# Inverse norms of q and k moved from a Pool power to a ScalarE logarithm and exponential with one VectorE Newton step, and all q/k scaling gathered on Pool

A Trainium2 kernel in raw Bass, reviewed for correctness before it was run.

## The reference

~~~python
import numpy as np
import jax
import jax.numpy as jnp
def _softmax(x, axis=-1):
    return jax.nn.softmax(x, axis=axis)
def _gelu(x):
    return jax.nn.gelu(x, approximate=True)
def _silu(x):
    return jax.nn.silu(x)
def _sigmoid(x):
    return jax.nn.sigmoid(x)
def _layernorm(x, axis=-1, eps=1e-05):
    m = jnp.mean(x, axis=axis, keepdims=True)
    v = jnp.var(x, axis=axis, keepdims=True)
    return (x - m) / jnp.sqrt(v + eps)
def _scatter_add(tgt, idx, src, axis=0):
    return tgt.at[idx].add(src)
def _segment_sum(src, seg, n):
    return jax.ops.segment_sum(src, seg, n)
kernel_name = 'mk_prb_d1_jaxref_r8_a0e742'
def setup_inputs(seed: int=0):
    np.random.seed(seed)
    _w = jnp.asarray
    def _L0_attn_setup():
        import math
        import jax, jax.numpy as jnp
        import numpy as np
        D, DK, DV = (128, 128, 128)
        B, S = (4, 256)
        key = jax.random.key(seed)
        ks = jax.random.split(key, 4)
        std_qk = math.sqrt(2.0 / (D + DK))
        std_v = math.sqrt(2.0 / (D + DV))
        return {'X': jax.random.normal(ks[0], (B, S, D), dtype=jnp.float32), 'W_q': jax.random.normal(ks[1], (D, DK), dtype=jnp.float32) * std_qk, 'W_k': jax.random.normal(ks[2], (D, DK), dtype=jnp.float32) * std_qk, 'W_v': jax.random.normal(ks[3], (D, DV), dtype=jnp.float32) * std_v, 'b_q': jnp.zeros((DK,), dtype=jnp.float32), 'b_k': jnp.zeros((DK,), dtype=jnp.float32), 'b_v': jnp.zeros((DV,), dtype=jnp.float32)}
    _L0_attn_in = _L0_attn_setup()
    def _L0_ffn_setup():
        import jax, jax.numpy as jnp
        import numpy as np
        DIM = 128
        DEPTH = 6
        HEADS = 16
        DIM_HEAD = 64
        WINDOW = 32
        INNER = HEADS * DIM_HEAD
        DIM_INNER = int(DIM * 4 * 2 / 3)
        QK_SCALE = 8.0
        def shift_tokens(t):
            a, s = jnp.split(t, 2, -1)
            s = jnp.pad(s, ((0, 0), (1, 0), (0, 0)))[:, :-1]
            return jnp.concatenate([a, s], -1)
        def l2norm(t):
            return t / jnp.maximum(jnp.linalg.norm(t, axis=-1, keepdims=True), 1e-12)
        def rotate_half(x):
            x1, x2 = jnp.split(x, 2, -1)
            return jnp.concatenate([-x2, x1], -1)
        def rotary_tables(n):
            half = jnp.arange(0, DIM_HEAD, 2, dtype=jnp.float32)
            inv_freq = 1.0 / 10000.0 ** (half / DIM_HEAD)
            t = jnp.arange(n, dtype=jnp.float32)
            freqs = t[:, None] * inv_freq[None, :]
            freqs = jnp.concatenate([freqs, freqs], -1)
            base_scale = (half + 0.4 * DIM_HEAD) / (1.4 * DIM_HEAD)
            power = (t - n // 2) / (WINDOW // 2)
            scale = base_scale[None, :] ** power[:, None]
            scale = jnp.concatenate([scale, scale], -1)
            return (freqs, scale)
        def local_attention(q, k, v):
            b, h, n, d = q.shape
            w = WINDOW
            nw = n // w
            bq = q.reshape(b, h, nw, w, d)
            bk = k.reshape(b, h, nw, w, d)
            bv = v.reshape(b, h, nw, w, d)
            def look(t):
                p = jnp.pad(t, ((0, 0), (0, 0), (1, 0), (0, 0), (0, 0)))
                return jnp.concatenate([p[:, :, :nw], p[:, :, 1:]], axis=3)
            bk2, bv2 = (look(bk), look(bv))
            seq = jnp.arange(n).reshape(nw, w)
            seq_p = jnp.pad(seq, ((1, 0), (0, 0)), constant_values=-1)
            jt = jnp.concatenate([seq_p[:nw], seq_p[1:]], axis=1)
            it = seq[:, :, None]
            jb = jt[:, None, :]
            mask = (it < jb) | (it > jb + w) | (jb == -1)
            sim = jnp.einsum('bhwie,bhwje->bhwij', bq, bk2) * QK_SCALE
            sim = jnp.where(mask, -jnp.finfo(sim.dtype).max, sim)
            attn = jax.nn.softmax(sim, -1)
            out = jnp.einsum('bhwij,bhwje->bhwie', attn, bv2)
            return out.reshape(b, h, n, d)
        def attn_layer(x, Wqkv, qs, ksc, Wo):
            b, n, _ = x.shape
            qkv = x @ Wqkv
            q, k, v = jnp.split(qkv, 3, -1)
            sh = lambda t: t.reshape(b, n, HEADS, DIM_HEAD).transpose(0, 2, 1, 3)
            q, k, v = (sh(q), sh(k), sh(v))
            q = l2norm(q) * qs
            k = l2norm(k) * ksc
            freqs, scale = rotary_tables(n)
            cos, sin = (jnp.cos(freqs), jnp.sin(freqs))
            q = q * cos * scale + rotate_half(q) * sin * scale
            inv = 1.0 / scale
            k = k * cos * inv + rotate_half(k) * sin * inv
            out = local_attention(q, k, v)
            out = out.transpose(0, 2, 1, 3).reshape(b, n, INNER)
            return out @ Wo
        def ffn_layer(x, g, bln, W1, b1, W2, b2):
            mu = x.mean(-1, keepdims=True)
            var = ((x - mu) ** 2).mean(-1, keepdims=True)
            xn = (x - mu) / jnp.sqrt(var + 1e-05) * g + bln
            hg = xn @ W1 + b1
            a, gate = jnp.split(hg, 2, -1)
            return a * jax.nn.gelu(gate, approximate=False) @ W2 + b2
        key = jax.random.key(seed)
        ks = jax.random.split(key, 8)
        B, N = (2, 256)
        init = lambda k, shape: jax.random.normal(k, shape, jnp.float32) * 0.02
        return {'x': jax.random.normal(ks[0], (B, N, DIM), jnp.float32), 'Wqkv': init(ks[1], (DEPTH, DIM, 3 * INNER)), 'q_scale': jnp.ones((DEPTH, DIM_HEAD), jnp.float32), 'k_scale': jnp.ones((DEPTH, DIM_HEAD), jnp.float32), 'Wo': init(ks[2], (DEPTH, INNER, DIM)), 'ln_g': jnp.ones((DEPTH, DIM), jnp.float32), 'ln_b': jnp.zeros((DEPTH, DIM), jnp.float32), 'W1': init(ks[3], (DEPTH, DIM, 2 * DIM_INNER)), 'b1': jnp.zeros((DEPTH, 2 * DIM_INNER), jnp.float32), 'W2': init(ks[4], (DEPTH, DIM_INNER, DIM)), 'b2': jnp.zeros((DEPTH, DIM), jnp.float32)}
    _L0_ffn_in = _L0_ffn_setup()
    _d = {'L0_attn_X': _L0_attn_in['X'], 'L0_attn_W_q': _L0_attn_in['W_q'], 'L0_attn_W_k': _L0_attn_in['W_k'], 'L0_attn_W_v': _L0_attn_in['W_v'], 'L0_attn_b_q': _L0_attn_in['b_q'], 'L0_attn_b_k': _L0_attn_in['b_k'], 'L0_attn_b_v': _L0_attn_in['b_v'], 'L0_ffn_Wqkv': _L0_ffn_in['Wqkv'], 'L0_ffn_q_scale': _L0_ffn_in['q_scale'], 'L0_ffn_k_scale': _L0_ffn_in['k_scale'], 'L0_ffn_Wo': _L0_ffn_in['Wo'], 'L0_ffn_ln_g': _L0_ffn_in['ln_g'], 'L0_ffn_ln_b': _L0_ffn_in['ln_b'], 'L0_ffn_W1': _L0_ffn_in['W1'], 'L0_ffn_b1': _L0_ffn_in['b1'], 'L0_ffn_W2': _L0_ffn_in['W2'], 'L0_ffn_b2': _L0_ffn_in['b2']}
    _x0 = _d['L0_attn_X']
    _d['L0_attn_X'] = jax.random.normal(jax.random.fold_in(jax.random.key(seed), 1), (8, 256, 128), dtype=_x0.dtype)
    del _x0
    return _d
def reference(L0_attn_X, L0_attn_W_q, L0_attn_W_k, L0_attn_W_v, L0_attn_b_q, L0_attn_b_k, L0_attn_b_v, L0_ffn_Wqkv, L0_ffn_q_scale, L0_ffn_k_scale, L0_ffn_Wo, L0_ffn_ln_g, L0_ffn_ln_b, L0_ffn_W1, L0_ffn_b1, L0_ffn_W2, L0_ffn_b2):
    def _L0_attn_ref(X, W_q, W_k, W_v, b_q, b_k, b_v):
        import math
        import jax, jax.numpy as jnp
        import numpy as np
        D, DK, DV = (128, 128, 128)
        B, S = (4, 256)
        scale = 1.0 / math.sqrt(DK)
        Q = X @ W_q + b_q
        K = X @ W_k + b_k
        V = X @ W_v + b_v
        A = jnp.einsum('bsd,btd->bst', Q, K) * scale
        A = jax.nn.softmax(A, axis=2)
        return jnp.einsum('bst,btv->bsv', A, V)
    def _L0_ffn_ref(x, Wqkv, q_scale, k_scale, Wo, ln_g, ln_b, W1, b1, W2, b2):
        import jax, jax.numpy as jnp
        import numpy as np
        DIM = 128
        DEPTH = 6
        HEADS = 16
        DIM_HEAD = 64
        WINDOW = 32
        INNER = HEADS * DIM_HEAD
        DIM_INNER = int(DIM * 4 * 2 / 3)
        QK_SCALE = 8.0
        def shift_tokens(t):
            a, s = jnp.split(t, 2, -1)
            s = jnp.pad(s, ((0, 0), (1, 0), (0, 0)))[:, :-1]
            return jnp.concatenate([a, s], -1)
        def l2norm(t):
            return t / jnp.maximum(jnp.linalg.norm(t, axis=-1, keepdims=True), 1e-12)
        def rotate_half(x):
            x1, x2 = jnp.split(x, 2, -1)
            return jnp.concatenate([-x2, x1], -1)
        def rotary_tables(n):
            half = jnp.arange(0, DIM_HEAD, 2, dtype=jnp.float32)
            inv_freq = 1.0 / 10000.0 ** (half / DIM_HEAD)
            t = jnp.arange(n, dtype=jnp.float32)
            freqs = t[:, None] * inv_freq[None, :]
            freqs = jnp.concatenate([freqs, freqs], -1)
            base_scale = (half + 0.4 * DIM_HEAD) / (1.4 * DIM_HEAD)
            power = (t - n // 2) / (WINDOW // 2)
            scale = base_scale[None, :] ** power[:, None]
            scale = jnp.concatenate([scale, scale], -1)
            return (freqs, scale)
        def local_attention(q, k, v):
            b, h, n, d = q.shape
            w = WINDOW
            nw = n // w
            bq = q.reshape(b, h, nw, w, d)
            bk = k.reshape(b, h, nw, w, d)
            bv = v.reshape(b, h, nw, w, d)
            def look(t):
                p = jnp.pad(t, ((0, 0), (0, 0), (1, 0), (0, 0), (0, 0)))
                return jnp.concatenate([p[:, :, :nw], p[:, :, 1:]], axis=3)
            bk2, bv2 = (look(bk), look(bv))
            seq = jnp.arange(n).reshape(nw, w)
            seq_p = jnp.pad(seq, ((1, 0), (0, 0)), constant_values=-1)
            jt = jnp.concatenate([seq_p[:nw], seq_p[1:]], axis=1)
            it = seq[:, :, None]
            jb = jt[:, None, :]
            mask = (it < jb) | (it > jb + w) | (jb == -1)
            sim = jnp.einsum('bhwie,bhwje->bhwij', bq, bk2) * QK_SCALE
            sim = jnp.where(mask, -jnp.finfo(sim.dtype).max, sim)
            attn = jax.nn.softmax(sim, -1)
            out = jnp.einsum('bhwij,bhwje->bhwie', attn, bv2)
            return out.reshape(b, h, n, d)
        def attn_layer(x, Wqkv, qs, ksc, Wo):
            b, n, _ = x.shape
            qkv = x @ Wqkv
            q, k, v = jnp.split(qkv, 3, -1)
            sh = lambda t: t.reshape(b, n, HEADS, DIM_HEAD).transpose(0, 2, 1, 3)
            q, k, v = (sh(q), sh(k), sh(v))
            q = l2norm(q) * qs
            k = l2norm(k) * ksc
            freqs, scale = rotary_tables(n)
            cos, sin = (jnp.cos(freqs), jnp.sin(freqs))
            q = q * cos * scale + rotate_half(q) * sin * scale
            inv = 1.0 / scale
            k = k * cos * inv + rotate_half(k) * sin * inv
            out = local_attention(q, k, v)
            out = out.transpose(0, 2, 1, 3).reshape(b, n, INNER)
            return out @ Wo
        def ffn_layer(x, g, bln, W1, b1, W2, b2):
            mu = x.mean(-1, keepdims=True)
            var = ((x - mu) ** 2).mean(-1, keepdims=True)
            xn = (x - mu) / jnp.sqrt(var + 1e-05) * g + bln
            hg = xn @ W1 + b1
            a, gate = jnp.split(hg, 2, -1)
            return a * jax.nn.gelu(gate, approximate=False) @ W2 + b2
        for i in range(DEPTH):
            x = attn_layer(shift_tokens(x), Wqkv[i], q_scale[i], k_scale[i], Wo[i]) + x
            x = ffn_layer(shift_tokens(x), ln_g[i], ln_b[i], W1[i], b1[i], W2[i], b2[i]) + x
        return x
    x = L0_attn_X
    xn = _layernorm(x, axis=-1)
    x = x + _L0_attn_ref(xn, L0_attn_W_q, L0_attn_W_k, L0_attn_W_v, L0_attn_b_q, L0_attn_b_k, L0_attn_b_v) + _L0_ffn_ref(xn, L0_ffn_Wqkv, L0_ffn_q_scale, L0_ffn_k_scale, L0_ffn_Wo, L0_ffn_ln_g, L0_ffn_ln_b, L0_ffn_W1, L0_ffn_b1, L0_ffn_W2, L0_ffn_b2)
    return x
_drawn_inputs = setup_inputs
def setup_inputs(seed=0):
    import zlib
    import numpy as np
    out = dict(_drawn_inputs(seed))
    spreads = {'L0_attn_b_q': (0.0, 2.0),
     'L0_attn_b_k': (0.0, 2.0),
     'L0_attn_b_v': (0.0, 0.456),
     'L0_ffn_q_scale': (1.0, 0.6),
     'L0_ffn_k_scale': (1.0, 0.6),
     'L0_ffn_ln_g': (1.0, 0.6),
     'L0_ffn_ln_b': (0.0, 0.8),
     'L0_ffn_b1': (0.0, 0.8),
     'L0_ffn_b2': (0.0, 0.1)}
    factors = {'L0_ffn_W1': 3.654, 'L0_ffn_W2': 3.586, 'L0_attn_W_q': 2.682}
    for name, (base, spread) in spreads.items():
        noise = np.random.default_rng([zlib.crc32(name.encode()), seed]).standard_normal(out[name].shape)
        drawn = base * np.exp(spread * noise) if base else spread * noise
        out[name] = jnp.asarray(drawn.astype(out[name].dtype))
    for name, factor in factors.items():
        out[name] = (out[name] * factor).astype(out[name].dtype)
    return out
~~~

## The kernel before

This version passed the check below.

Parts that the change does not touch are left out, as marked.

~~~python
from contextlib import ExitStack
import concourse.bass as bass
import numpy as np
from concourse import mybir
F32 = mybir.dt.float32
F32R = mybir.dt.float32r
BF16 = mybir.dt.bfloat16
ALU = mybir.AluOpType
ACT = mybir.ActivationFunctionType
AX = mybir.AxisListType
P = 128
SEQS, LEN = 8, 256
TILES = LEN // P
DEPTH, HEADS, DH, WIN = 6, 16, 64, 32
INNER = HEADS * DH
HD = DH // 2
PAIRS = HEADS // 2
HID = int(P * 4 * 2 / 3)
HCH = 3
HLAST = HID - 2 * P
STEPS = DEPTH * SEQS
CH = 512
CHH = CH // DH
QKV = 3 * INNER
WLOADS = 7
WCH = QKV // CH
MASKED = -1.0e30
FIRST, LAST = 2, STEPS - 2
EPS = 1e-5
# ... lines 30 to 37 left out
def program(nc, X, Wq, Wk, Wv, bq, bk, bv, Wqkv, q_scale, k_scale, Wo, ln_g, ln_b, W1, b1, W2, b2,
            rot_base, masks, ident_f, out):
    ctx = ExitStack()
    with ctx:
        def sb(name, cols, dt=F32):
            return ctx.enter_context(nc.sbuf_tensor(name, [P, cols], dt))
        def sem(name):
            return ctx.enter_context(nc.semaphore(name))
# ... lines 46 to 59 left out
        shift = sb("shift", DEPTH)
        rbase = sb("rbase", 4 * TILES * DH)
        scales = sb("scales", 2 * DEPTH * DH)
        rtab = sb("rtab", DEPTH * 4 * TILES * DH)
        xin = sb("xin", TILES * P)
        x_hi = sb("x_hi", LEN, F32R)
        x_lo = sb("x_lo", LEN, F32R)
        sq = sb("sq", 2 * CH)
        t1 = sb("t1", 2 * CH)
        t2 = sb("t2", 2 * CH)
        rot = sb("rot", TILES * 4 * CH)
        n2 = sb("n2", TILES * 2 * HEADS)
        n2c = sb("n2c", TILES * 2 * HEADS)
        rnorm = sb("rnorm", TILES * 2 * HEADS)
        minus_half = sb("minus_half", HEADS)
        eps = sb("eps", TILES)
        qz = sb("qz", PAIRS * 8 * 64)
        kt = sb("kt", PAIRS * (WIN + LEN))
        v = sb("v", TILES * INNER)
        vb = sb("vb", TILES * INNER)
        es = sb("es", 2 * CH)
        m8 = sb("m8", 2 * PAIRS)
        s8 = sb("s8", 2 * PAIRS)
        r8 = sb("r8", 2 * PAIRS)
        pz = sb("pz", 2 * PAIRS * P)
        ot = sb("ot", PAIRS * LEN)
        xm = sb("xm", TILES * P)
# ... lines 87 to 97 left out
        def early(cols):
            nonlocal place
            place += cols
            return rot[:, place - cols:place]
        aw = early(3 * P)
        abv = early(P)
# ... lines 104 to 118 left out
        bank = [ctx.enter_context(nc.psum_tensor(f"bank{i}", [P, CH], F32)) for i in range(8)]
# ... lines 120 to 133 left out
        s_xt = sem("s_xt")
        s_xs = sem("s_xs")
        s_xl = sem("s_xl")
        s_qk = sem("s_qk")
        s_vp = sem("s_vp")
        s_sq = sem("s_sq")
        s_t1 = sem("s_t1")
        s_rot = sem("s_rot")
        s_n2 = sem("s_n2")
        s_add = sem("s_add")
        s_n2c = sem("s_n2c")
        s_rn = sem("s_rn")
        s_qsc = sem("s_qsc")
        s_ksc = sem("s_ksc")
        s_qt = sem("s_qt")
        s_qte = sem("s_qte")
        s_v = sem("s_v")
        s_vb0 = sem("s_vb0")
        s_vb1 = sem("s_vb1")
        s_s = sem("s_s")
        s_max = sem("s_max")
        s_sub = sem("s_sub")
        s_exp = sem("s_exp")
        s_sum = sem("s_sum")
        s_rec = sem("s_rec")
        s_p = sem("s_p")
# ... lines 160 to 195 left out
        def tokens(t, n, T, k=1):
            return t[:, bass.ds((n % SEQS) * (TILES * P) + T * P, k * P)]
        def heads(a):
            return a.rearrange("p (h c) -> p h c", c=DH)
        def table(n, kind, T, half=None):
            off = layer(n) * (4 * TILES * DH) + (kind * TILES + T) * DH
            w = DH
            if half is not None:
                off, w = off + half * (DH // 2), DH // 2
            return rtab[:, bass.ds(off, w)].unsqueeze(1).to_broadcast([P, CHH, w])
        def over(a, k, w):
            return a.unsqueeze(2).to_broadcast([P, k, w])
        qz5 = qz[:, :].rearrange("p (a w h q) -> p a w h q", a=PAIRS, w=8, h=2)
        kt3 = kt[:, :].rearrange("p (a t) -> p a t", a=PAIRS)
        pz4 = pz[:, :].rearrange("p (b s c) -> p b s c", b=2, s=2)
        pz5 = pz[:, :].rearrange("p (b s h q) -> p b s h q", b=2, s=2, h=HEADS)
        ot6 = ot[:, :].rearrange("p (a t s l q) -> p a t s l q", a=PAIRS, t=TILES, s=2, l=2)
        def some(s):
            return not isinstance(s, int) or 0 <= s < SEQS
        block = ctx.enter_context(nc.Block())
        def chunk_of(i):
            return i * CH, (i if i < 4 else None)
        @block.sync
        def _(sp):
            sp.dma_start(acc[:, :].rearrange("p (s t c) -> p s t c", s=SEQS, t=TILES),
                         X.rearrange("s (t p) c -> p s t c", p=P)).then_inc(s_x, 16)
            for dst, src in ((ident[:, :], ident_f), (maskf[:, :], masks),
# ... lines 223 to 226 left out
                             (abv[:, :], bv.partition_broadcast(P)),
                             (scales[:, 0:DEPTH * DH], q_scale.rearrange("l c -> (l c)").partition_broadcast(P)),
                             (scales[:, DEPTH * DH:], k_scale.rearrange("l c -> (l c)").partition_broadcast(P)),
                             ):
                sp.dma_start(dst, src).then_inc(s_const, 16)
# ... lines 232 to 234 left out
            def weights(l):
# ... lines 236 to 239 left out
                for j in range(HCH):
                    rows = P if j < 2 else HLAST
                    sp.dma_start(w_2[0:rows, bass.ds(p * HCH * P + j * P, P)],
                                 W2[bass.ds(l * HID + j * P, rows), :]).then_inc(s_w, 16)
# ... lines 244 to 279 left out
        NCONST = 13
        @block.gpsimd
        def _(pool):
            g = nc.gpsimd
            g.memset(minus_half[:, :], -0.5)
            g.memset(eps[:, :], EPS)
            g.memset(qz[:, :], 0.0)
            g.memset(kt[:, :], 0.0)
            g.memset(xf[:, :], 0.0).then_inc(s_zero, 1)
            pool.wait_ge(s_l0, 2 * SEQS * TILES)
            g.tensor_scalar(ve0[:, :].unsqueeze(2), mv0[:, :].rearrange("p (k a) -> p k a", a=2)[:, :, 1:2],
                            EPS, 1.0, ALU.add, ALU.mult).then_inc(s_l0p, 1)
            pool.wait_ge(s_l0p, 1)
            g.tensor_tensor(rs0[:, :], ve0[:, :], minus_half[:, 0:SEQS * TILES], ALU.pow).then_inc(s_l0p, 1)
            pool.wait_ge(s_const, 16 * NCONST)
            rt = rtab[:, :].rearrange("p (l k t c) -> p l k t c", l=DEPTH, k=4, t=TILES)
            rb = rbase[:, :].rearrange("p (k t c) -> p k t c", k=4, t=TILES)
            sc = scales[:, :].rearrange("p (z l c) -> p z l c", z=2, l=DEPTH)
            for z in range(2):
                for T in range(TILES):
                    g.tensor_tensor(rt[:, :, 2 * z, T, :], sc[:, z],
                                    rb[:, 2 * z, T, :].unsqueeze(1).to_broadcast([P, DEPTH, DH]), ALU.mult)
                    for h in range(2):
                        last = g.tensor_tensor(
                            rt[:, :, 2 * z + 1, T, h * HD:(h + 1) * HD], sc[:, z, :, (1 - h) * HD:(2 - h) * HD],
                            rb[:, 2 * z + 1, T, h * HD:(h + 1) * HD].unsqueeze(1).to_broadcast([P, DEPTH, HD]),
                            ALU.mult)
            last.then_inc(s_rbase, 1)
            def add(n, T, m):
                i = 4 * T + m
                pool.wait_ge(s_rot, nth(8, n, i + 1))
                pool.wait_ge(s_qt, nth(8, n - 1, 4 * T + 4))
                b = (m % 2) * CH
                g.tensor_tensor(rot[:, i * CH:(i + 1) * CH], t1[:, b:b + CH], t2[:, b:b + CH], ALU.add)\
                 .then_inc(s_add, 1)
            def norms(n, T, k):
                w = slice((2 * T + k) * HEADS, (2 * T + k + 1) * HEADS)
                pool.wait_ge(s_n2c, nth(4, n, 2 * T + k + 1))
                if k:
                    pool.wait_ge(s_ksc, nth(4, n - 1, 2 * T + 2))
                g.tensor_tensor(rnorm[:, w], n2c[:, w], minus_half[:, :], ALU.pow).then_inc(s_rn, 1)
            def scale_q(n, T, m):
                pool.wait_ge(s_add, nth(8, n, 4 * T + m + 1))
                pool.wait_ge(s_rn, nth(4, n, 2 * T + 1))
                c = heads(rot[:, (4 * T + m) * CH:(4 * T + m + 1) * CH])
                r = rnorm[:, T * 2 * HEADS + m * CHH:T * 2 * HEADS + (m + 1) * CHH]
                g.tensor_tensor(c, c, over(r, CHH, DH), ALU.mult).then_inc(s_qsc, 1)
            def divide(n, u):
                pool.wait_ge(s_rec, nth(4, n, u + 1))
                e = heads(es[:, (u % 2) * CH:(u % 2 + 1) * CH])
                g.tensor_tensor(e, e, over(r8[:, (u % 2) * PAIRS:(u % 2 + 1) * PAIRS], PAIRS, DH), ALU.mult)\
                 .then_inc(s_p, 1)
            def rstd_(n):
                pool.wait_ge(s_mv, nth(2, n, 2))
                g.tensor_tensor(ve[:, :].unsqueeze(2), mv[:, :].rearrange("p (k a) -> p k a", a=2)[:, :, 1:2],
                                eps[:, :].unsqueeze(2), ALU.add).then_inc(s_ve, 1)
                pool.wait_ge(s_ve, nth(1, n, 1))
                g.tensor_tensor(rstd[:, :], ve[:, :], minus_half[:, 0:TILES], ALU.pow).then_inc(s_rstd, 1)
            def iteration(n):
                nx, m = n + 1, n - 1
                if live(n):
                    scale_q(n, 0, 1)
                if live(m):
                    divide(m, 2)
                if live(m - 1):
                    rstd_(m - 1)
                if live(n):
                    add(n, 1, 0)
                    add(n, 1, 1)
                    norms(n, 1, 0)
                if live(m):
                    divide(m, 3)
                if live(n):
                    add(n, 1, 2)
                    scale_q(n, 1, 0)
                    add(n, 1, 3)
                    scale_q(n, 1, 1)
                    norms(n, 1, 1)
                if live(nx):
                    add(nx, 0, 0)
                    add(nx, 0, 1)
                    norms(nx, 0, 0)
                if live(n):
                    divide(n, 0)
                if live(nx):
                    scale_q(nx, 0, 0)
                if live(n):
                    divide(n, 1)
                if live(nx):
                    add(nx, 0, 2)
                    add(nx, 0, 3)
                    norms(nx, 0, 1)
            for n in range(-2, FIRST):
                iteration(n)
            with pool.Fori(FIRST, LAST) as n:
                iteration(n)
            for n in range(LAST, STEPS + 2):
                iteration(n)
        @block.scalar
        def _(act):
            a = nc.scalar
            act.wait_ge(s_const, 16 * NCONST)
            act.wait_ge(s_zero, 2)
            def first_copy_p(s):
# ... lines 384 to 396 left out
            def first_exps(s):
# ... lines 398 to 400 left out
                for T in range(TILES):
                    a.activation(aprob[:, T * LEN:(T + 1) * LEN], pS[:, T * LEN:(T + 1) * LEN], ACT.Exp,
                                 scale=float(P) ** -0.5, bias=am2[:, T:T + 1],
                                 accum_out=as2[:, T:T + 1]).then_inc(s_a["exp"], 1)
            def first_attention(s):
# ... lines 406 to 426 left out
            def split_hi(n, chunks):
                def body():
                    act.wait_ge(s_wq, layer(n) * 16 + 16)
                    if chunks[-1] < 4:
                        act.wait_ge(s_qk, nth(8, n - 1, 4 + chunks[-1] + 1))
                    else:
                        act.wait_ge(s_vp, nth(4, n - 1, 4))
                    for c in chunks:
                        a.activation(w_hi[:, c * CH:(c + 1) * CH], w_new[:, c * CH:(c + 1) * CH], ACT.Copy)\
                         .then_inc(s_wh, 1)
                if not isinstance(n, int):
# ... lines 438 to 448 left out
            def square(n, T, m):
                i = 4 * T + m
                act.wait_ge(s_qk, nth(8, n, i + 1))
                act.wait_ge(s_n2, nth(8, n, i - 1))
                a.activation(sq[:, (m % 2) * CH:(m % 2 + 1) * CH], pQ[m % 2][:, :], ACT.Square).then_inc(s_sq, 1)
            def copy_v(n, T, c):
                act.wait_ge(s_vp, nth(4, n, 2 * T + c + 1))
                act.wait_ge(s_av, nth(4, n - 1, 2 * T + 1))
                act.wait_ge(s_vb1, nth(32, n - 1, 32))
                if T == 0:
                    act.wait_ge(s_vb0, nth(16, n - 1, 16))
                a.activation(v[:, T * INNER + c * CH:T * INNER + (c + 1) * CH], pV[2 * T + c][:, :], ACT.Copy)\
                 .then_inc(s_v, 1)
            def take_qk(n, T, g):
                act.wait_ge(s_qt, nth(8, n, 4 * T + g + 1))
                act.wait_ge(s_s, nth(4, n - 1, 2 if T == 0 and g < 2 else 4))
                pr = slice(4 * (g % 2), 4 * (g % 2) + 4)
                src = pT[:, :].rearrange("p (a w q) -> p a w q", a=4, w=4)
                if g < 2:
                    for h in range(2):
                        r = slice(64 * h, 64 * h + 64)
                        a.activation(qz5[r, pr, 4 * T:4 * T + 4, h, :], src[r], ACT.Copy).then_inc(s_qte, 1)
                else:
                    a.activation(kt3[:, pr, WIN + T * P:WIN + (T + 1) * P],
                                 pT[:, :].rearrange("p (a t) -> p a t", a=4), ACT.Copy).then_inc(s_qte, 1)
            def exps(n, u):
                act.wait_ge(s_sub, nth(4, n, u + 1))
                e = es[:, (u % 2) * CH:(u % 2 + 1) * CH]
                a.activation(e, e, ACT.Exp, scale=8.0).then_inc(s_exp, 1)
            def take_p(n, u):
                act.wait_ge(s_pt, nth(4, n, u + 1))
                act.wait_ge(s_av, nth(4, n, u - 1))
                for s in range(2):
                    r = slice(64 * s, 64 * s + 64)
                    a.activation(pz4[r, u % 2, s, :], pP[r, :], ACT.Copy).then_inc(s_pte, 1)
            def take_o(n, u):
                T, al = u // 2, 1 - u % 2
                act.wait_ge(s_av, nth(4, n, u + 1))
# ... lines 487 to 493 left out
            def affine(n):
                act.wait_ge(s_f3, nth(1, n, 1))
                a.activation(xg[:, :], pF[:, 0:LEN], ACT.Identity, bias=shift[:, bass.ds(layer(n), 1)],
                             scale=gain[:, bass.ds(layer(n), 1)]).then_inc(s_xg, 1)
            def gelu(n):
                act.wait_ge(s_gt, nth(2, n, 2))
# ... lines 500 to 506 left out
                     .then_inc(s_ht, 1)
            def iteration(n):
                nx, m = n + 1, n - 1
                if live(m):
                    take_o(m, 1)
                if live(n):
                    square(n, 1, 1)
                if live(m):
                    exps(m, 3)
                if live(n):
                    take_qk(n, 0, 1)
                    copy_v(n, 0, 1)
                if live(m):
                    take_p(m, 2)
                if live(n):
                    square(n, 1, 2)
                    split_hi(nx, (0, 1))
                    take_qk(n, 0, 2)
                if live(m - 1):
                    affine(m - 1)
                if live(n):
                    square(n, 1, 3)
                if live(m):
                    take_o(m, 2)
                if live(n):
                    take_qk(n, 0, 3)
                    copy_v(n, 1, 0)
                if live(nx):
                    shifted(nx, 0)
                    shifted(nx, 1)
                if live(n):
                    copy_v(n, 1, 1)
                if live(m - 1):
                    gelu(m - 1)
                if live(m):
                    take_p(m, 3)
                if live(nx):
                    split_hi(nx, (2, 3))
                    square(nx, 0, 0)
                    split_hi(nx, (4, 5))
                    square(nx, 0, 1)
                if live(n):
                    exps(n, 0)
                    take_qk(n, 1, 0)
                if live(m):
                    take_o(m, 3)
                if live(m - 1):
                    take_h(m - 1)
                if live(n):
                    take_qk(n, 1, 1)
                    take_qk(n, 1, 2)
                    exps(n, 1)
                if live(nx):
                    square(nx, 0, 2)
                if live(n):
                    take_qk(n, 1, 3)
                if live(nx):
                    square(nx, 0, 3)
                if live(n):
                    take_p(n, 0)
                if live(m):
                    shifted_f(m)
                if live(nx + 1):
                    copy_in(nx + 1)
                if live(nx):
                    square(nx, 1, 0)
                    take_qk(nx, 0, 0)
                if live(n):
                    take_p(n, 1)
                    exps(n, 2)
                    take_o(n, 0)
                if live(m):
                    residual(m)
                if live(nx):
                    copy_v(nx, 0, 0)
            split_hi(0, (0, 1))
            for n in range(-2, FIRST):
                iteration(n)
            with act.Fori(FIRST, LAST) as n:
# ... lines 586 to 589 left out
        def _(dve):
# ... lines 591 to 601 left out
            d.tensor_copy(identh[:, :], ident[:, :])
            d.tensor_scalar(x_hi[:, 0:1], ident[:, 0:1], 0.0, None, ALU.mult)
            d.tensor_scalar(x_lo[:, 0:1], ident[:, 0:1], 0.0, None, ALU.mult)
            d.tensor_copy(mask[:, :], maskf[:, :]).then_inc(s_zero, 1)
            def first_normalise(s):
                for k in range(TILES * s, TILES * (s + 1)):
                    last = d.tensor_scalar(x_tok[:, k * P:(k + 1) * P], acc[:, k * P:(k + 1) * P],
                                           mv0[:, 2 * k:2 * k + 1], rs0[:, k:k + 1], ALU.subtract, ALU.mult)
                last.then_inc(s_xready, 1)
            def first_take_in(s):
# ... lines 612 to 614 left out
            def first_maxima(s):
# ... lines 616 to 619 left out
                dve.wait_ge(s_a["max"], nth(1, s, 1))
                d.tensor_scalar(am2[:, :], am2[:, :], -float(P) ** -0.5, None, ALU.mult).then_inc(s_a["neg"], 1)
            def first_bias(s):
                dve.wait_ge(s_a["qkv"], nth(3, s, 3))
                dve.wait_ge(s_a["o"], nth(1, s - 2, 1))
                d.tensor_tensor(av[:, bass.ds((s % 2) * LEN, LEN)].rearrange("p (t c) -> p t c", t=TILES),
                                pG[:, 0:LEN].rearrange("p (t c) -> p t c", t=TILES),
                                abv[:, :].unsqueeze(1).to_broadcast([P, TILES, P]), ALU.add).then_inc(s_a["v"], 1)
            def first_add(s):
                dve.wait_ge(s_a["rec"], nth(1, s, 1))
                dve.wait_ge(s_a["o"], nth(1, s, 1))
                for T in range(TILES):
                    o = acc[:, bass.ds(s * LEN + T * P, P)]
                    last = d.scalar_tensor_tensor(out=o, in0=pO[:, T * P:(T + 1) * P], scalar=ar2[:, T:T + 1],
                                                  in1=o, op0=ALU.mult, op1=ALU.add)
                last.then_inc(s_a["done"], 1)
            def first_reciprocals(s):
# ... lines 637 to 662 left out
            def split_lo(n, chunks):
                def body():
                    for c in chunks:
                        dve.wait_ge(s_zero, 2)
                        dve.wait_ge(s_wh, layer(n) * WCH + c + 1)
                        w = slice(c * CH, (c + 1) * CH)
                        d.tensor_tensor(w_lo[:, w], w_new[:, w], w_hi[:, w].bitcast(F32), ALU.subtract)\
                         .then_inc(s_wl, 1)
# ... lines 671 to 681 left out
            def rotate(n, T, m):
                i, kind, b = 4 * T + m, 2 * (m // 2), (m % 2) * CH
                dve.wait_ge(s_sq, nth(8, n, i + 1))
                dve.wait_ge(s_add, nth(8, n, i - 1))
                src = heads(pQ[m % 2][:, :])
                d.tensor_tensor(heads(t1[:, b:b + CH]), src, table(n, kind, T), ALU.mult).then_inc(s_t1, 1)
                o2 = heads(t2[:, b:b + CH])
                d.tensor_tensor(o2[:, :, 0:HD], src[:, :, HD:], table(n, kind + 1, T, 0), ALU.mult)
                d.tensor_tensor(o2[:, :, HD:], src[:, :, 0:HD], table(n, kind + 1, T, 1), ALU.mult)\
                 .then_inc(s_rot, 1)
                d.tensor_reduce(n2[:, T * 2 * HEADS + m * CHH:T * 2 * HEADS + (m + 1) * CHH],
                                heads(sq[:, b:b + CH]), op=ALU.add, axis=AX.X).then_inc(s_n2, 1)
            def guard(n, T, k):
                c = 2 * T + k
                w = slice(c * HEADS, (c + 1) * HEADS)
                dve.wait_ge(s_n2, nth(8, n, 2 * c + 2))
                dve.wait_ge(s_rn, nth(4, n - 1, c + 1))
                d.tensor_scalar(n2c[:, w], n2[:, w], 1e-24, None, ALU.max).then_inc(s_n2c, 1)
            def scale_k(n, T, m):
                dve.wait_ge(s_add, nth(8, n, 4 * T + m + 1))
                dve.wait_ge(s_rn, nth(4, n, 2 * T + 2))
                c = heads(rot[:, (4 * T + m) * CH:(4 * T + m + 1) * CH])
                r = rnorm[:, T * 2 * HEADS + m * CHH:T * 2 * HEADS + (m + 1) * CHH]
                d.tensor_tensor(c, c, over(r, CHH, DH), ALU.mult).then_inc(s_ksc, 1)
            def eight(t, u):
                return t[:, (u % 2) * PAIRS:(u % 2 + 1) * PAIRS]
            def maxima(n, u):
                dve.wait_ge(s_s, nth(4, n, u + 1))
                d.tensor_reduce(eight(m8, u), heads(pS[:, :]), op=ALU.max, axis=AX.X).then_inc(s_max, 1)
            def less_max(n, u):
                dve.wait_ge(s_max, nth(4, n, u + 1))
                dve.wait_ge(s_pt, nth(4, n, u - 1))
                d.tensor_tensor(heads(es[:, (u % 2) * CH:(u % 2 + 1) * CH]), heads(pS[:, :]),
                                over(eight(m8, u), PAIRS, DH), ALU.subtract).then_inc(s_sub, 1)
            def sums(n, u):
                dve.wait_ge(s_exp, nth(4, n, u + 1))
                d.tensor_reduce(eight(s8, u), heads(es[:, (u % 2) * CH:(u % 2 + 1) * CH]), op=ALU.add, axis=AX.X)\
                 .then_inc(s_sum, 1)
            def reciprocals(n, u):
                dve.wait_ge(s_sum, nth(4, n, u + 1))
                d.reciprocal(eight(r8, u), eight(s8, u)).then_inc(s_rec, 1)
            def middle(n, T):
                dve.wait_ge(s_wo, nth(2, n, T + 1))
                dve.wait_ge(s_f1, nth(1, n - 1, 1))
                dve.wait_ge(s_res, nth(1, n - 1, 1))
                d.tensor_tensor(xm[:, T * P:(T + 1) * P], pO[:, 0:P], tokens(x_tok, n, T), ALU.add)\
                 .then_inc(s_mid, 1)
            def stats(n):
# ... lines 730 to 737 left out
            def normalise(n):
                dve.wait_ge(s_rstd, nth(1, n, 1))
                for T in range(TILES):
                    d.tensor_scalar(xn[:, T * P:(T + 1) * P], pF[:, T * P:(T + 1) * P], mv[:, 2 * T:2 * T + 1],
                                    rstd[:, T:T + 1], ALU.subtract, ALU.mult).then_inc(s_xn, 1)
            def bias_gate(n):
                dve.wait_ge(s_f4g, nth(1, n, 1))
                for T in range(TILES):
                    d.tensor_tensor(gt[:, T * HID:(T + 1) * HID], pH[T][:, 0:HID],
                                    b_1[:, bass.ds(par(n) * 2 * HID + HID, HID)], ALU.add).then_inc(s_gt, 1)
            def bias_hidden(n):
                dve.wait_ge(s_f4a, nth(1, n, 1))
                for T in range(TILES):
                    d.tensor_tensor(am[:, T * HID:(T + 1) * HID], pH[T][:, 0:HID],
                                    b_1[:, bass.ds(par(n) * 2 * HID, HID)], ALU.add).then_inc(s_am, 1)
            def gated(n):
                dve.wait_ge(s_gg, nth(1, n, 1))
                dve.wait_ge(s_am, nth(2, n, 2))
                d.tensor_tensor(am[:, :], am[:, :], gt[:, :], ALU.mult).then_inc(s_hm, 1)
            def finish(n):
                dve.wait_ge(s_f6, nth(1, n, 1))
                dve.wait_ge(s_res, nth(1, n, 1))
                for T in range(TILES):
                    o = tokens(x_tok, n, T)
                    last = d.tensor_tensor(o, pH[T][:, 0:P], o, ALU.add)
                last.then_inc(s_xready, 1)
            def iteration(n):
                nx, m = n + 1, n - 1
                if live(n):
                    scale_k(n, 0, 2)
                if live(m):
                    less_max(m, 3)
                if live(n):
                    rotate(n, 1, 1)
                if live(m - 1):
                    normalise(m - 1)
                if live(n):
                    guard(n, 1, 0)
                    scale_k(n, 0, 3)
                if live(m):
                    sums(m, 3)
                    middle(m, 0)
                    reciprocals(m, 3)
                if live(n):
                    rotate(n, 1, 2)
                    split_lo(nx, (0, 1))
                    rotate(n, 1, 3)
                if live(m - 1):
                    bias_gate(m - 1)
                if live(nx):
                    rest(nx)
                if live(n):
                    guard(n, 1, 1)
                    maxima(n, 0)
                if live(m - 1):
                    bias_hidden(m - 1)
                if live(n):
                    less_max(n, 0)
                if live(m - 1):
                    gated(m - 1)
                if live(nx):
                    split_lo(nx, (2, 3))
                    rotate(nx, 0, 0)
                    split_lo(nx, (4, 5))
                    rotate(nx, 0, 1)
                if live(n):
                    maxima(n, 1)
                if live(nx):
                    guard(nx, 0, 0)
                if live(n):
                    less_max(n, 1)
                    scale_k(n, 1, 2)
                    sums(n, 0)
                    reciprocals(n, 0)
                    scale_k(n, 1, 3)
                if live(m - 1):
                    finish(m - 1)
                if live(n):
                    sums(n, 1)
                if live(m):
                    middle(m, 1)
                if live(nx):
                    rotate(nx, 0, 2)
                if live(n):
                    reciprocals(n, 1)
                if live(nx):
                    rotate(nx, 0, 3)
                if live(n):
                    maxima(n, 2)
                if live(nx):
                    guard(nx, 0, 1)
                if live(n):
                    less_max(n, 2)
                if live(nx):
                    rotate(nx, 1, 0)
# ... lines 833 to 848 left out
            dve.wait_ge(s_xready, STEPS + SEQS)
            d.tensor_tensor(acc[:, :], acc[:, :], x_tok[:, :], ALU.add).then_inc(s_fin, 1)
        @block.tensor
        def _(pe):
# ... lines 853 to 922 left out
            def product(o, T, c):
                x, w = slice(T * P, (T + 1) * P), slice(c * CH, (c + 1) * CH)
                mm(o[:, :], x_hi[:, x], w_hi[:, w], stop=False)
                mm(o[:, :], x_hi[:, x], w_lo[:, w], start=False, stop=False)
# ... lines 927 to 933 left out
            def project_v(n, T, c):
                pe.wait_ge(s_xl, nth(2, n, 2))
                if T == 0:
                    pe.wait_ge(s_wl, layer(n) * WCH + 4 + c + 1)
                if T == 0 and c == 0:
                    pe.wait_ge(s_xready, nth(1, n - 3, SEQS + 1))
                elif T == 0:
                    pe.wait_ge(s_v, nth(4, n, 1))
                elif c == 0:
                    pe.wait_ge(s_sub, nth(4, n - 1, 4))
                else:
                    pe.wait_ge(s_ot, nth(4, n - 1, 3))
                product(pV[2 * T + c], T, 4 + c).then_inc(s_vp, 1)
            def turn_qk(n, T, g):
                if g < 2:
                    pe.wait_ge(s_qsc, nth(4, n, 2 * T + g + 1))
                else:
                    pe.wait_ge(s_ksc, nth(4, n, 2 * T + g - 1))
                if g == 0 and T == 0:
                    pe.wait_ge(s_qte, nth(12, n - 1, 12))
                elif g == 0:
                    pe.wait_ge(s_qte, nth(12, n, 6))
                    if live(n + 1):
                        pe.wait_ge(s_xl, nth(2, n + 1, 2))
                else:
                    pe.wait_ge(s_qte, nth(12, n, 6 * T + (2 * g if g < 3 else 5)))
                for k in range(4):
                    last = t.transpose(pT[:, k * P:(k + 1) * P],
                                       rot[:, (4 * T + g) * CH + k * P:(4 * T + g) * CH + (k + 1) * P], ident[:, :])
                last.then_inc(s_qt, 1)
            def scores(n, u):
                T, al = u // 2, 1 - u % 2
                pe.wait_ge(s_qte, nth(12, n, 6 * T + 6))
                if u == 0:
                    pe.wait_ge(s_v, nth(4, n, 3))
                else:
                    pe.wait_ge(s_sub, nth(4, n, u))
                first = int(T == 0 and al == 0)
# ... lines 972 to 983 left out
            def turn_p(n, u):
                pe.wait_ge(s_p, nth(4, n, u + 1))
                pe.wait_ge(s_pte, nth(8, n, 2 * u))
                for k in range(4):
                    c = (u % 2) * CH + k * P
                    last = t.transpose(pP[:, k * P:(k + 1) * P], es[:, c:c + P], ident[:, :])
                last.then_inc(s_pt, 1)
            def values(n, u):
# ... lines 992 to 995 left out
                elif T:
                    pe.wait_ge(s_vb1, nth(32, n, 32))
                else:
                    pe.wait_ge(s_vb0, nth(16, n, 16))
                if u < 3:
                    pe.wait_ge(s_ot, nth(4, n, u))
                elif live(n + 1):
                    pe.wait_ge(s_v, nth(4, n + 1, 4))
                else:
                    pe.wait_ge(s_ot, nth(4, n, 3))
                if al:
                    pe.wait_ge(s_mid, nth(2, n, T))
                src = v if al else vb
                for h in range(HEADS):
                    pair, hh = h // 2, h % 2
                    last = mm(pO[64 * hh:64 * hh + 64, pair * 64:pair * 64 + 64],
                              src[:, T * INNER + h * DH:T * INNER + (h + 1) * DH],
                              pz5[:, u % 2, :, h, :])
                last.then_inc(s_av, 1)
# ... lines 1015 to 1037 left out
            def hidden(n, half):
                if half:
                    pe.wait_ge(s_xg, nth(1, n, 1))
                    if live(n + 2):
                        pe.wait_ge(s_v, nth(4, n + 2, 2))
                else:
                    pe.wait_ge(s_gt, nth(2, n, 2))
                for T in range(TILES):
                    last = mm(pH[T][:, 0:HID], xg[:, T * P:(T + 1) * P],
                              w_1[:, bass.ds(par(n) * 2 * HID + half * HID, HID)])
                last.then_inc(s_f4g if half else s_f4a, 1)
            def turn_h(n):
                pe.wait_ge(s_hm, nth(1, n, 1))
                for T in range(TILES):
                    for j in range(HCH):
                        w = P if j < 2 else HLAST
                        c = T * HID + j * P
                        last = t.transpose(pH[T][0:w, j * P:(j + 1) * P], am[:, c:c + w], ident[:, :])
                last.then_inc(s_f5, 1)
            def down(n):
                pe.wait_ge(s_ht, nth(4, n, 4))
                for T in range(TILES):
                    for j in range(HCH):
                        k = P if j < 2 else HLAST + 1
                        c = (T * HCH + j) * P
                        last = mm(pH[T][:, 0:P], ht[0:k, c:c + P],
# ... lines 1064 to 1150 left out
def constants():
    f = np.float32
    half = np.arange(0, DH, 2, dtype=f)
    inv_freq = (f(1.0) / np.power(f(10000.0), half / f(DH))).astype(f)
    t = np.arange(LEN, dtype=f)
    freqs = (t[:, None] * inv_freq[None, :]).astype(f)
    base = ((half + f(0.4 * DH)) / f(1.4 * DH)).astype(f)
    power = (t - f(LEN // 2)) / f(WIN // 2)
    scale = np.power(base[None, :], power[:, None]).astype(f)
    cos, sin = np.cos(freqs), np.sin(freqs)
    rows = []
    for s in (scale, f(1.0) / scale):
        rows.append(np.concatenate([cos * s, cos * s], 1))
        rows.append(np.concatenate([-sin * s, sin * s], 1))
    rot_base = np.stack(rows).reshape(4, TILES, P, DH).transpose(2, 0, 1, 3).reshape(P, -1).astype(f)
    q = np.arange(P) % WIN
    j = np.arange(2 * WIN)
# ... lines 1168 to 1171 left out
_INS = ["X", "W_q", "W_k", "W_v", "b_q", "b_k", "b_v"]
_FFN = ["Wqkv", "q_scale", "k_scale", "Wo", "ln_g", "ln_b", "W1", "b1", "W2", "b2"]
_FLAT = {"Wqkv": (DEPTH * P, QKV), "Wo": (DEPTH * INNER, P), "W1": (DEPTH * P, 2 * HID), "W2": (DEPTH * HID, P)}
def kernel(**inputs):
# ... lines 1176 to 1181 left out
    for n in _FFN:
        a = np.ascontiguousarray(inputs["L0_ffn_" + n])
        arrays[n] = a.reshape(_FLAT[n]) if n in _FLAT else a
    arrays.update(constants())
    arrays = {f"in_{n}": a for n, a in arrays.items()}
    args = [nc.dram_tensor(n, a.shape, mybir.dt.from_np(a.dtype), kind="ExternalInput").ap()
            for n, a in arrays.items()]
    out = nc.dram_tensor("out", (SEQS, LEN, P), F32, kind="ExternalOutput").ap()
# ... lines 1190 to 1193 left out
~~~

## The change

The inverse square root of each head's squared norm no longer uses Pool's `pow`. ScalarE forms a first guess exp(-0.5·ln x) in `roots`, and VectorE sharpens it with one Newton step in `square_root`. The k scaling leaves VectorE, so Pool's `scale` now multiplies all eight chunks of a step by `rnorm`. One semaphore, `s_sc`, counts those chunks in place of the separate q and k semaphores.

~~~diff
--- before.py
+++ after.py
@@ -70,8 +70,11 @@
         rot = sb("rot", TILES * 4 * CH)
         n2 = sb("n2", TILES * 2 * HEADS)
         n2c = sb("n2c", TILES * 2 * HEADS)
         rnorm = sb("rnorm", TILES * 2 * HEADS)
+        logs = sb("logs", TILES * 2 * HEADS)
+        first_r = sb("first_r", TILES * 2 * HEADS)
+        newton = sb("newton", 2 * HEADS)
         minus_half = sb("minus_half", HEADS)
         eps = sb("eps", TILES)
         qz = sb("qz", PAIRS * 8 * 64)
         kt = sb("kt", PAIRS * (WIN + LEN))
@@ -142,10 +145,13 @@
         s_n2 = sem("s_n2")
         s_add = sem("s_add")
         s_n2c = sem("s_n2c")
         s_rn = sem("s_rn")
-        s_qsc = sem("s_qsc")
-        s_ksc = sem("s_ksc")
+        s_log = sem("s_log")
+        s_r0 = sem("s_r0")
+        s_r0sq = sem("s_r0sq")
+        s_half = sem("s_half")
+        s_sc = sem("s_sc")
         s_qt = sem("s_qt")
         s_qte = sem("s_qte")
         s_v = sem("s_v")
         s_vb0 = sem("s_vb0")
@@ -311,20 +317,14 @@
                 pool.wait_ge(s_qt, nth(8, n - 1, 4 * T + 4))
                 b = (m % 2) * CH
                 g.tensor_tensor(rot[:, i * CH:(i + 1) * CH], t1[:, b:b + CH], t2[:, b:b + CH], ALU.add)\
                  .then_inc(s_add, 1)
-            def norms(n, T, k):
-                w = slice((2 * T + k) * HEADS, (2 * T + k + 1) * HEADS)
-                pool.wait_ge(s_n2c, nth(4, n, 2 * T + k + 1))
-                if k:
-                    pool.wait_ge(s_ksc, nth(4, n - 1, 2 * T + 2))
-                g.tensor_tensor(rnorm[:, w], n2c[:, w], minus_half[:, :], ALU.pow).then_inc(s_rn, 1)
-            def scale_q(n, T, m):
+            def scale(n, T, m):
                 pool.wait_ge(s_add, nth(8, n, 4 * T + m + 1))
-                pool.wait_ge(s_rn, nth(4, n, 2 * T + 1))
+                pool.wait_ge(s_rn, nth(4, n, 2 * T + m // 2 + 1))
                 c = heads(rot[:, (4 * T + m) * CH:(4 * T + m + 1) * CH])
                 r = rnorm[:, T * 2 * HEADS + m * CHH:T * 2 * HEADS + (m + 1) * CHH]
-                g.tensor_tensor(c, c, over(r, CHH, DH), ALU.mult).then_inc(s_qsc, 1)
+                g.tensor_tensor(c, c, over(r, CHH, DH), ALU.mult).then_inc(s_sc, 1)
             def divide(n, u):
                 pool.wait_ge(s_rec, nth(4, n, u + 1))
                 e = heads(es[:, (u % 2) * CH:(u % 2 + 1) * CH])
                 g.tensor_tensor(e, e, over(r8[:, (u % 2) * PAIRS:(u % 2 + 1) * PAIRS], PAIRS, DH), ALU.mult)\
@@ -337,39 +337,41 @@
                 g.tensor_tensor(rstd[:, :], ve[:, :], minus_half[:, 0:TILES], ALU.pow).then_inc(s_rstd, 1)
             def iteration(n):
                 nx, m = n + 1, n - 1
                 if live(n):
-                    scale_q(n, 0, 1)
+                    scale(n, 0, 1)
+                    scale(n, 0, 2)
                 if live(m):
                     divide(m, 2)
                 if live(m - 1):
                     rstd_(m - 1)
                 if live(n):
+                    scale(n, 0, 3)
                     add(n, 1, 0)
                     add(n, 1, 1)
-                    norms(n, 1, 0)
                 if live(m):
                     divide(m, 3)
                 if live(n):
                     add(n, 1, 2)
-                    scale_q(n, 1, 0)
+                    scale(n, 1, 0)
                     add(n, 1, 3)
-                    scale_q(n, 1, 1)
-                    norms(n, 1, 1)
+                    scale(n, 1, 1)
                 if live(nx):
                     add(nx, 0, 0)
+                if live(n):
+                    scale(n, 1, 2)
+                if live(nx):
                     add(nx, 0, 1)
-                    norms(nx, 0, 0)
-                if live(n):
+                if live(n):
+                    scale(n, 1, 3)
                     divide(n, 0)
                 if live(nx):
-                    scale_q(nx, 0, 0)
+                    scale(nx, 0, 0)
                 if live(n):
                     divide(n, 1)
                 if live(nx):
                     add(nx, 0, 2)
                     add(nx, 0, 3)
-                    norms(nx, 0, 1)
             for n in range(-2, FIRST):
                 iteration(n)
             with pool.Fori(FIRST, LAST) as n:
                 iteration(n)
@@ -470,8 +472,16 @@
                         a.activation(qz5[r, pr, 4 * T:4 * T + 4, h, :], src[r], ACT.Copy).then_inc(s_qte, 1)
                 else:
                     a.activation(kt3[:, pr, WIN + T * P:WIN + (T + 1) * P],
                                  pT[:, :].rearrange("p (a t) -> p a t", a=4), ACT.Copy).then_inc(s_qte, 1)
+            def roots(n, T, k):
+                c = 2 * T + k
+                w = slice(c * HEADS, (c + 1) * HEADS)
+                act.wait_ge(s_n2c, nth(4, n, c + 1))
+                a.activation(logs[:, w], n2c[:, w], ACT.Ln).then_inc(s_log, 1)
+                act.wait_ge(s_log, nth(4, n, c + 1))
+                act.wait_ge(s_rn, nth(4, n - 1, c + 1))
+                a.activation(first_r[:, w], logs[:, w], ACT.Exp, scale=-0.5).then_inc(s_r0, 1)
             def exps(n, u):
                 act.wait_ge(s_sub, nth(4, n, u + 1))
                 e = es[:, (u % 2) * CH:(u % 2 + 1) * CH]
                 a.activation(e, e, ACT.Exp, scale=8.0).then_inc(s_exp, 1)
@@ -515,8 +525,10 @@
                     exps(m, 3)
                 if live(n):
                     take_qk(n, 0, 1)
                     copy_v(n, 0, 1)
+                if live(n):
+                    roots(n, 1, 0)
                 if live(m):
                     take_p(m, 2)
                 if live(n):
                     square(n, 1, 2)
@@ -535,8 +547,9 @@
                     shifted(nx, 0)
                     shifted(nx, 1)
                 if live(n):
                     copy_v(n, 1, 1)
+                    roots(n, 1, 1)
                 if live(m - 1):
                     gelu(m - 1)
                 if live(m):
                     take_p(m, 3)
@@ -556,8 +569,9 @@
                     take_qk(n, 1, 1)
                     take_qk(n, 1, 2)
                     exps(n, 1)
                 if live(nx):
+                    roots(nx, 0, 0)
                     square(nx, 0, 2)
                 if live(n):
                     take_qk(n, 1, 3)
                 if live(nx):
@@ -569,8 +583,9 @@
                 if live(nx + 1):
                     copy_in(nx + 1)
                 if live(nx):
                     square(nx, 1, 0)
+                    roots(nx, 0, 1)
                     take_qk(nx, 0, 0)
                 if live(n):
                     take_p(n, 1)
                     exps(n, 2)
@@ -694,16 +709,25 @@
             def guard(n, T, k):
                 c = 2 * T + k
                 w = slice(c * HEADS, (c + 1) * HEADS)
                 dve.wait_ge(s_n2, nth(8, n, 2 * c + 2))
-                dve.wait_ge(s_rn, nth(4, n - 1, c + 1))
+                dve.wait_ge(s_half, nth(4, n - 1, c + 1))
                 d.tensor_scalar(n2c[:, w], n2[:, w], 1e-24, None, ALU.max).then_inc(s_n2c, 1)
-            def scale_k(n, T, m):
-                dve.wait_ge(s_add, nth(8, n, 4 * T + m + 1))
-                dve.wait_ge(s_rn, nth(4, n, 2 * T + 2))
-                c = heads(rot[:, (4 * T + m) * CH:(4 * T + m + 1) * CH])
-                r = rnorm[:, T * 2 * HEADS + m * CHH:T * 2 * HEADS + (m + 1) * CHH]
-                d.tensor_tensor(c, c, over(r, CHH, DH), ALU.mult).then_inc(s_ksc, 1)
+            def square_root(n, T, k):
+                c = 2 * T + k
+                w = slice(c * HEADS, (c + 1) * HEADS)
+                z, h = newton[:, 0:HEADS], newton[:, HEADS:2 * HEADS]
+                dve.wait_ge(s_r0, nth(4, n, c + 1))
+                dve.wait_ge(s_half, nth(4, n, c))
+                d.tensor_tensor(z, first_r[:, w], first_r[:, w], ALU.mult).then_inc(s_r0sq, 1)
+                dve.wait_ge(s_r0sq, nth(4, n, c + 1))
+                dve.wait_ge(s_rn, nth(4, n, c))
+                d.scalar_tensor_tensor(out=h, in0=n2c[:, w], scalar=-0.5, in1=z, op0=ALU.mult, op1=ALU.mult)\
+                 .then_inc(s_half, 1)
+                dve.wait_ge(s_half, nth(4, n, c + 1))
+                dve.wait_ge(s_sc, nth(8, n - 1, 2 * c + 2))
+                d.scalar_tensor_tensor(out=rnorm[:, w], in0=h, scalar=1.5, in1=first_r[:, w], op0=ALU.add,
+                                       op1=ALU.mult).then_inc(s_rn, 1)
             def eight(t, u):
                 return t[:, (u % 2) * PAIRS:(u % 2 + 1) * PAIRS]
             def maxima(n, u):
                 dve.wait_ge(s_s, nth(4, n, u + 1))
@@ -763,24 +787,24 @@
                 last.then_inc(s_xready, 1)
             def iteration(n):
                 nx, m = n + 1, n - 1
                 if live(n):
-                    scale_k(n, 0, 2)
+                    square_root(n, 0, 1)
                 if live(m):
                     less_max(m, 3)
                 if live(n):
                     rotate(n, 1, 1)
                 if live(m - 1):
                     normalise(m - 1)
                 if live(n):
                     guard(n, 1, 0)
-                    scale_k(n, 0, 3)
                 if live(m):
                     sums(m, 3)
                     middle(m, 0)
                     reciprocals(m, 3)
                 if live(n):
                     rotate(n, 1, 2)
+                    square_root(n, 1, 0)
                     split_lo(nx, (0, 1))
                     rotate(n, 1, 3)
                 if live(m - 1):
                     bias_gate(m - 1)
@@ -792,8 +816,9 @@
                 if live(m - 1):
                     bias_hidden(m - 1)
                 if live(n):
                     less_max(n, 0)
+                    square_root(n, 1, 1)
                 if live(m - 1):
                     gated(m - 1)
                 if live(nx):
                     split_lo(nx, (2, 3))
@@ -805,19 +830,18 @@
                 if live(nx):
                     guard(nx, 0, 0)
                 if live(n):
                     less_max(n, 1)
-                    scale_k(n, 1, 2)
                     sums(n, 0)
                     reciprocals(n, 0)
-                    scale_k(n, 1, 3)
                 if live(m - 1):
                     finish(m - 1)
                 if live(n):
                     sums(n, 1)
                 if live(m):
                     middle(m, 1)
                 if live(nx):
+                    square_root(nx, 0, 0)
                     rotate(nx, 0, 2)
                 if live(n):
                     reciprocals(n, 1)
                 if live(nx):
@@ -944,12 +968,9 @@
                 else:
                     pe.wait_ge(s_ot, nth(4, n - 1, 3))
                 product(pV[2 * T + c], T, 4 + c).then_inc(s_vp, 1)
             def turn_qk(n, T, g):
-                if g < 2:
-                    pe.wait_ge(s_qsc, nth(4, n, 2 * T + g + 1))
-                else:
-                    pe.wait_ge(s_ksc, nth(4, n, 2 * T + g - 1))
+                pe.wait_ge(s_sc, nth(8, n, 4 * T + g + 1))
                 if g == 0 and T == 0:
                     pe.wait_ge(s_qte, nth(12, n - 1, 12))
                 elif g == 0:
                     pe.wait_ge(s_qte, nth(12, n, 6))
~~~

## The check

The check is the build for the chip, then a run in the instruction-level simulator with its race detector on. The run must end, and the outputs must be finite and agree with the reference within bounds. The ways it can end:

A. it passes
B. a data race: two accesses to the same memory (SBUF, PSUM or DRAM) that nothing orders, a PSUM bank conflict among them
C. a semaphore race: a wait that different increments can meet, or an increment or clear that is not ordered with a wait and can change what the wait sees
D. deadlock or hang: instructions wait on each other for ever, whether the build finds the cycle, the simulator stops, or the run times out
E. NaN or inf turns up in an output or on the way
F. wrong values: finite, but they differ from the reference by more than the check allows
G. a read of memory that was never written or still holds another tile's data, or an access out of bounds
H. the build refuses the kernel: no space, an operand or instruction that the hardware rules do not allow, or a check of the builder such as low-precision accumulation
I. the chip stops the program with an error

## The review, before the run

Let c = 2T+k. Group c serves chunks 2c and 2c+1.

**Counts.**
- Pool runs `scale(nx,0,0)` in one trip. In the next trip it runs (0,1), (0,2), (0,3), (1,0), (1,1), (1,2), (1,3). `s_sc` therefore rises 8 per step in chunk order, and `s_sc, nth(8, n, 4 * T + g + 1)` names the right chunk.
- `square_root` runs (nx,0,0), then (n,0,1), (n,1,0), (n,1,1). `roots` has the same order. `s_log`, `s_r0`, `s_r0sq`, `s_half` and `s_rn` each rise 4 per step in order of c.
- Each of these semaphores is incremented by one engine only. The `live` guards match on ACT, DVE and Pool in the prologue and tail.

**Buffers.**
- `n2c`: `guard` waits `s_half, nth(4, n - 1, c + 1)`. That follows the Newton read, and through `s_r0` it also follows the Ln read.
- `logs`: the Exp read waits for `s_log`. The next Ln waits for `s_n2c`, which comes after `s_half` and so after the earlier Exp.
- `first_r`: Exp waits `s_rn, nth(4, n - 1, c + 1)`, the increment of its last reader.
- `newton` is single-buffered. The write of z waits `s_half, nth(4, n, c)` and the write of h waits `s_rn, nth(4, n, c)`, so the previous readers are done. Both same-engine reads wait for `s_r0sq` or `s_half`; the Trainium skill's VectorE page says program order alone would not make them safe.
- `rnorm`: its writer waits `s_sc, nth(8, n - 1, 2 * c + 2)`, which covers both reading chunks. Its reader waits `2 * T + m // 2 + 1`, giving c+1.
- `rot`: the add is followed by `s_add`, the in-place scale by `s_sc`, and the transpose by `s_qt`. The next add waits for `s_qt`.
- `n2`: its rewrite used to be ordered after `guard` through Pool. It is now ordered through `roots`, a later `square` and `s_sq`.

**Deadlock.**
- ACT `roots(n,1,0)` needs `guard(n,1,0)`. That needs `rotate(n,1,1)`, whose `square` is earlier on ACT. It also needs `normalise(m-1)`, which comes from Pool after `scale(n,0,2)` and `divide(m,2)`. Both rest on work from the previous ACT trip.
- `roots(n,1,1)` needs `bias_gate`, `rest(nx)` and `rotate(n,1,3)`. The following `gelu` already needed `bias_gate`, and the shift copies and `copy_v(n,1,1)` are earlier on ACT.
- `roots(nx,0,1)` needs `maxima(n,2)`, hence `scores(n,2)`. No PE work ahead of that score can need ACT work after this root: `turn_qk(nx,0,1)` was already tied to `guard(nx,0,1)` in the passing version.
- `square_root(nx,0,0)` needs ACT only up to `roots(nx,0,0)`. The next instruction on each side, `square` and `rotate(nx,0,2)`, had the same tie.

**Least trust.** Two new edges depend on hidden lines.
- `scale(nx,0,0)` now follows `finish(m-1)` and `middle(m,1)`. PE must therefore issue the down and output projections before `turn_qk(nx,0,0)`. The latter already waits for `take_qk(n,1,3)`, well after `take_o(m,3)` and `take_h(m-1)` on ACT, so that order is very likely.
- `divide(m,2)` now sits behind `scale(n,0,2)`, hence behind the end of the previous DVE trip. PE must issue `scores(m,3)` and the statistics inputs before `turn_p(m,2)`. `take_p(m,2)` stands in the next ACT trip, which fits.

**Space.** 64+64+32 fp32 columns add 640 bytes per partition. Visible tensors take about 114 KB; a guess at the hidden ones brings the total near 200 KB of roughly 208 KiB. The overlay of early buffers on `rot` shows space is tight. Three net semaphores are minor.

**Numerics.** h = -0.5·x·r0² and r = (h+1.5)·r0 is the correct Newton step. A relative error e becomes about 1.5e². The 165 ULP that the skill's ScalarE page measures for exp is about 2e-5, leaving under 1e-9 before rounding. The floor 1e-24 gives r0 = 1e12 and z = 1e24, both finite. No input to Ln is zero or negative.

**Operands.** All are fp32 in SBUF at partition 0. `scalar_tensor_tensor` and Exp with a float scale are already used, and an immediate scalar is ordinary.

A 82%, B 3%, C 1%, D 7%, E 1%, F 2%, G 1%, H 3%, I 0%

Forecast: A

## The result

The version passed the check. It also gave the right result on a Trainium2 chip.

## Why

The run passed and the chip agreed, so nothing below is a fault. Each slip named is read from the code and was not run.

**Which chunk `s_sc` counts.** Pool is the only engine that increments it. It issues `scale(nx, 0, 0)` in one trip and the other seven chunks in the next trip, in chunk order. That makes `pe.wait_ge(s_sc, nth(8, n, 4 * T + g + 1))` mean chunk 4T+g. If a k chunk of tile 0 were scaled after `scale(n, 1, 0)`, the count would be right and the chunk wrong.

**`rnorm`.** One write by `square_root` serves two chunks. The reader's wait became `nth(4, n, 2 * T + m // 2 + 1)`. The old `2 * T + 1` would not have waited for the own group of the k chunks, m = 2 and 3. In the other direction, `dve.wait_ge(s_sc, nth(8, n - 1, 2 * c + 2))` covers both readers, where `2 * c + 1` would by itself cover only the first.

**`n2c`, `logs`, `first_r`.** ScalarE and VectorE both read `n2c`. `guard` waits on `s_half`. The multiply that raises `s_half` waited for `s_r0sq`, whose producer waited for `s_r0`. `s_r0` comes from the exponential, which waited for `s_log`, so both readers have finished. `first_r` is held by `act.wait_ge(s_rn, nth(4, n - 1, c + 1))`, its last reader's increment.

**`newton`.** One pair of 16-column halves serves every group. Each stage waits for the previous one through `s_r0sq` and `s_half`. The write of h waits `s_rn, nth(4, n, c)`, the previous group's last read. The wait on `s_half` before z repeats one that the preceding `square_root` has already passed.

**Deadlock at `square_root(nx, 0, 0)`.**
- On VectorE the order is `guard(nx, 0, 0)`, `less_max(n, 1)`, then `square_root(nx, 0, 0)`.
- On ScalarE it is `exps(n, 1)`, then `roots(nx, 0, 0)`.
- `exps(n, 1)` waits for `less_max(n, 1)`, and the root waits for the guard. Both producers stand before the VectorE wait.
- With `square_root(nx, 0, 0)` placed directly after the guard, VectorE would wait for a root that stands behind `exps(n, 1)`. `exps(n, 1)` would wait for a `less_max` that stands behind VectorE's wait.

**Deadlock at `roots(nx, 0, 1)`.**
- On VectorE, `maxima(n, 2)` stands before `guard(nx, 0, 1)`, so the root needs `scores(n, 2)`.
- On ScalarE the root now stands before `take_qk(nx, 0, 0)` and `take_p(n, 1)`, so PE must not need either one before that score.
- `turn_qk(nx, 0, 1)` was tied to the guard already.
- `values(n, 1)` waits `s_ot, nth(4, n, u)` for `take_o(n, 0)`. That stands after `exps(n, 2)`, which needs `less_max(n, 2)`, which stands after the guard. Neither could precede the score in the earlier passing version.

**Numbers.** With r0 = exp(-0.5 ln x), h = -0.5·x·r0² and r = (h + 1.5)·r0 is the Newton step. It turns a relative error e into about 1.5e². Even an error of 1e-3 in the guess would leave 1.5e-6. The floor of 1e-24 keeps the logarithm finite.

**Not settled.** The PE trip order, `nth`, `live` and part of the SBUF allocations are in omitted lines. The pass shows that they fit; the text alone does not. No run isolates any single wait, so it is not shown which waits are strictly needed. No time is shown, so any gain is unknown.

## On a chip

A simulator pass leaves open whether the right table set is active at each call; the Trainium skill's page "ScalarE: Activation LUTs" says a function missing from the active set gives wrong values without a fault. Here the chip run gave the right result, and the Newton step in the code makes the inverse norms insensitive to small table errors.

## The review in hindsight

The forecast of A was right. Two steps decided it: the count "`s_sc` therefore rises 8 per step in chunk order", and following each of the new buffers to its last reader.

Two arguments were thinner than their conclusions. For `roots(nx,0,1)` the review said "No PE work ahead of that score can need ACT work after this root" and gave only `turn_qk(nx,0,1)` as the reason. `values(n,1)` also needs ScalarE work behind that root, namely `take_p(n,1)`. The printed `s_ot` wait in `values`, with `exps(n, 2)` standing before `take_o(n, 0)`, closes that case and could have been quoted.

In the numerics it took the measured error of exp alone as e. The error of the logarithm, halved, also enters the guess. The figure of under 1e-9 is therefore not established, but the squaring in the Newton step leaves ample room, so the conclusion that the step is accurate enough stands.

The space estimate was called a guess and was one. The two edges named as least trusted rest on omitted lines, and the pass bears them out.

## What to carry to other kernels

When a calculation moves from one engine to a chain over several, list the last reader of every intermediate buffer on each engine that reads it and find the wait that carries that reader's increment back to the next writer, reads on the same engine included. When two semaphores are merged into one, check that no wait on it can be met by different increments and that they come in the order in which the waits count; a single engine whose compute instructions increment it in that order gives both. For each new wait, write down what stands before its producer on the other engine, because placing the wait a few calls earlier can close a cycle.
